# A change to a kernel

A Trainium2 kernel in raw Bass. Each change is traced through the code before it is run; then its result is given, and at the end why.

## The inputs

From the reference program:

~~~python
kernel_name = 'mk_sandwich_d1_jaxref_r8_cef3d3'
~~~

The reference program's inputs, by name, type and shape:

~~~text
L0_attn_u: float32 [16, 256, 128]
L0_attn_k: float32 [128, 1024]
L0_attn_skip: float32 [128]
L0_ffn_ew: float32 [6, 3]
L0_ffn_act_w: float32 [6]
L0_ffn_We: float32 [20, 128, 128]
L0_ffn_be: float32 [20, 128]
L0_ffn_Wq: float32 [6, 128, 128]
L0_ffn_Wk: float32 [6, 128, 128]
L0_ffn_Wv: float32 [6, 128, 128]
L0_ffn_Wo: float32 [6, 128, 128]
L0_ffn_ln_g: float32 [128]
L0_ffn_ln_b: float32 [128]
~~~

## The kernel

This version passes the check below. Parts that the changes do not touch are left out, as marked.

~~~python
import numpy as np
import concourse.bass as bass
from concourse import mybir
from contextlib import ExitStack
F32 = mybir.dt.float32
BF16 = mybir.dt.bfloat16
ALU = mybir.AluOpType
ACT = mybir.ActivationFunctionType
AX = mybir.AxisListType
P = 128
D = 128
BATCH, SEQ = 16, 256
TILES = SEQ // P
HEADS, DH = 8, 16
NODES, MAX_PREV = 6, 5
GROUP = 4
GROUPS = BATCH // GROUP
GT = GROUP * TILES
DFT = 2 * P
UNITS = NODES * BATCH
PAIRS = 7
STACK = PAIRS * DH
SHIFT = 3
HALF = HEADS // 2
LAST_STEP = UNITS + 3
BEFORE_SECOND_LAST, BEFORE_LAST, IN_LAST, BEHIND = range(4)
SLOTS = 4
def edges():
    lind, out = 0, []
    for c in range(NODES):
        nsrc = min(c + 1, MAX_PREV)
        first = c - nsrc
        out.append(((c - 1, first, first + nsrc // 2), (lind + nsrc - 1, lind, lind + nsrc // 2)))
        lind += nsrc
    return out
EDGES = edges()
PLACE = {-1: 0, 0: 1, 1: 2, 2: 3, 3: 4, 4: 4, 5: 0}
PLACES = 5
def transforms():
    n = np.arange(DFT)[:, None]
    f = np.arange(P)[None, :]
    re = np.cos(2 * np.pi * n * f / DFT)
    im = -np.sin(2 * np.pi * n * f / DFT)
# ... lines 44 to 53 left out
MATS = 10
RE0, IM0, RN0, RE1, IM1, RN1, IN0, INV_R, NEG_R, INV_I = range(MATS)
class Step:
    def __init__(self, base, reg=None):
        self.base, self.reg = base, reg
    def back(self, lag):
        return Step(self.base - lag, self.reg)
    @property
    def exists(self):
        return self.reg is not None or 0 <= self.base < UNITS
    def count(self, mult, add=0, per=1):
        value = mult * (self.base // per) + add
        return value if self.reg is None else self.reg * (4 * mult // per) + value
def build(nc, u, k, skip, ew, act_w, We, be, Wq, Wk, Wv, Wo, ln_g, ln_b, dft, out):
    ctx = ExitStack()
    with ctx:
        def sb(name, shape, dt=F32):
            return ctx.enter_context(nc.sbuf_tensor(name, shape, dt))
        def sem(name):
            return ctx.enter_context(nc.semaphore(name))
        node = sb("node", [P, PLACES, BATCH * SEQ])
        x1 = sb("x1", [P, GROUPS, GT * D])
        w_q = sb("w_q", [P, NODES, D])
        w_qh = sb("w_qh", [P, NODES, D])
# ... lines 78 to 91 left out
        scratch = nc.dram_tensor("parts_scratch", (2, 2, 3, DH, HEADS, SEQ), BF16, kind="Internal").ap()
        prepare(nc, locals())
        attend(nc, locals())
class Norms:
    def __init__(self, nc, c, name, tiles, eps, exponent=None):
        sb = lambda n, s: c.enter_context(nc.sbuf_tensor(f"{name}_{n}", s, F32))
        sem = lambda n: c.enter_context(nc.semaphore(f"{name}_{n}"))
        self.nc, self.tiles, self.eps, self.exponent = nc, tiles, eps, exponent
        self.stats, self.mv = sb("stats", [P, 2, tiles, 6]), sb("mv", [P, 2, tiles, 2])
        self.var, self.root, self.inv, self.t, self.bias = (sb(n, [P, 2, tiles]) for n in ("var", "root", "inv", "t", "bias"))
        self.step = sem("step")
        self.var_ready = sem("var_ready")
        self.root_ready = sem("root_ready")
        self.inv_ready = sem("inv_ready")
        self.applied = sem("applied")
        self.steps = 0
    def link(self, dve, ins):
        self.steps += 1
        ins.then_inc(self.step, 1)
        dve.wait_ge(self.step, self.steps)
def row_variances(norm, dve, g, tile):
    nc, s, n = norm.nc, g % 2, norm.tiles
    if g >= 2:
        dve.wait_ge(norm.applied, n * (g - 1))
    for i in range(n):
        last = nc.vector.bn_stats(norm.stats[:, s, i, :], tile(i))
    norm.link(dve, last)
    for i in range(n):
        last = nc.vector.bn_aggr(norm.mv[:, s, i, :], norm.stats[:, s, i, :])
    norm.link(dve, last)
    nc.vector.tensor_scalar(norm.var[:, s], norm.mv[:, s, :, 1], norm.eps, None, ALU.add).then_inc(norm.var_ready, 1)
def row_roots(norm, act, g):
    act.wait_ge(norm.var_ready, g + 1)
    norm.nc.scalar.activation(norm.root[:, g % 2], norm.var[:, g % 2], ACT.Sqrt).then_inc(norm.root_ready, 1)
def row_scales(norm, dve, g):
    nc, s, link = norm.nc, g % 2, lambda i: norm.link(dve, i)
    inv, t = norm.inv[:, s], norm.t[:, s]
    dve.wait_ge(norm.root_ready, g + 1)
    link(nc.vector.reciprocal(inv, norm.root[:, s]))
    link(nc.vector.tensor_tensor(t, inv, inv, ALU.mult))
    link(nc.vector.tensor_tensor(t, t, norm.var[:, s], ALU.mult))
    link(nc.vector.tensor_scalar(t, t, -0.5, 1.5, ALU.mult, ALU.add))
    link(nc.vector.tensor_tensor(inv, inv, t, ALU.mult))
    nc.vector.scalar_tensor_tensor(out=norm.bias[:, s], in0=norm.mv[:, s, :, 0], scalar=-1.0, in1=inv,
                                   op0=ALU.mult, op1=ALU.mult).then_inc(norm.inv_ready, 1)
def row_powers(norm, pool, g):
    pool.wait_ge(norm.var_ready, g + 1)
    norm.nc.gpsimd.tensor_tensor(norm.inv[:, g % 2], norm.var[:, g % 2], norm.exponent[:, 0:norm.tiles], ALU.pow).then_inc(norm.root_ready, 1)
def row_biases(norm, dve, g):
    dve.wait_ge(norm.root_ready, g + 1)
    norm.nc.vector.scalar_tensor_tensor(out=norm.bias[:, g % 2], in0=norm.mv[:, g % 2, :, 0], scalar=-1.0, in1=norm.inv[:, g % 2],
                                        op0=ALU.mult, op1=ALU.mult).then_inc(norm.inv_ready, 1)
def apply_norm(norm, act, g, out, tile):
    act.wait_ge(norm.inv_ready, g + 1)
    s = g % 2
    for i in range(norm.tiles):
        norm.nc.scalar.activation(out(i), tile(i), ACT.Identity, scale=norm.inv[:, s, i:i + 1],
                                  bias=norm.bias[:, s, i:i + 1]).then_inc(norm.applied, 1)
def prepare(nc, v):
    k, skip, ew, act_w, We, be = v["k"], v["skip"], v["ew"], v["act_w"], v["We"], v["be"]
    w_q, w_qh, w_kh, w_v, w_o, b_q, b_k, b_v = (v[n] for n in ("w_q", "w_qh", "w_kh", "w_v", "w_o", "b_q", "b_k", "b_v"))
    ident, ident16, x1, node = v["ident"], v["ident16"], v["x1"], v["node"]
    FOLDS = 2 * NODES
    EDGE_COUNT = sum(min(c + 1, MAX_PREV) for c in range(NODES))
    CHUNK = FOLDS // GROUPS
    ROUNDS = GROUPS + 3
    ONES_FROM = STACK // 32 * 32
    with ExitStack() as c:
        sb = lambda n, s, dt=F32: c.enter_context(nc.sbuf_tensor(n, s, dt))
        sem = lambda n: c.enter_context(nc.semaphore(n))
# ... lines 162 to 183 left out
        bank = [c.enter_context(nc.psum_tensor(f"bank{i}", [P, 512], F32)) for i in range(8)]
# ... lines 185 to 198 left out
        x1g = x1[:, :, :].rearrange("p g (i d) -> p g i d", d=D)
        LOADED, SMALL = 16 * (3 * NODES + 4), 16 * 5
        def by_head(row):
            return row.rearrange("p o (h e) -> p e (o h)", h=HEADS)
        def by_width(row):
            return row.rearrange("p o (e h) -> p e (o h)", h=HEADS)
        def y_tile(g):
            return lambda i: y_bank[2 * (g % 2) + i // GROUP][:, (i % GROUP) * D:(i % GROUP + 1) * D]
        def turn_use(r, i):
            return 4 * min(r, GROUPS) + 2 * max(r - 3, 0) + i
        TERMS = [(0, 0, INV_R), (1, 1, NEG_R), (0, 1, INV_I), (1, 2, INV_I),
# ... lines 210 to 213 left out
        before = lambda g, share: sum(len(share(i)) for i in range(g))
        @block.sync
        def _(sp):
            sp.dma_start(k_in[:, :], k[:, 0:SEQ]).then_inc(k_loaded, 16)
            sp.dma_start(skip_in[:, :], skip.rearrange("(d o) -> d o", o=1)).then_inc(k_loaded, 16)
            for g in range(GROUPS):
                for t in range(TILES):
                    sp.dma_start(x1g[:, g, t * GROUP:(t + 1) * GROUP, :], xg[g, t]).then_inc(x_loaded[g], 16)
                if g == 0:
                    sp.dma_start(mats[:, :, :], v["dft"]).then_inc(mats_loaded, 16)
# ... lines 224 to 236 left out
            sp.dma_start(w_o[:, :, :], v["Wo"].rearrange("n d e -> d n e")).then_inc(loaded, 16)
        def products(eng, engine, g, mine, signal):
            eng.wait_ge(turn_read, turn_use(g, 4))
            if g >= 2:
                eng.wait_ge(y_written, 2 * (g - 1))
            of = lambda ap: ap.rearrange("p (b d) -> p b d", d=D)
            for n in mine:
                a, b, _ = TERMS[n]
                engine.tensor_tensor(of(prod[g % 2][:, n]), of(uf[:, g % 2, a]),
                                     coef[:, b:b + 1, :].to_broadcast([P, GROUP, D]), ALU.mult).then_inc(signal, 1)
        @block.gpsimd
        def _(pool):
            nc.gpsimd.memset(ident[:, :], 0.0).then_inc(zeroed, 1)
            nc.gpsimd.memset(ones[:, :], 1.0).then_inc(zeroed, 1)
            pool.wait_ge(zeroed, 2)
            nc.gpsimd.affine_select(out=ident[:, :], in_=ident[:, :], compare_op=ALU.not_equal, fill=1.0, base=0,
                                    pattern=[[-1, P]], channel_multiplier=1).then_inc(ident_ready, 1)
            pool.wait_ge(ident_ready, 1)
            nc.gpsimd.tensor_copy(ident16[:, :], ident[:, :]).then_inc(done, 1)
            nc.gpsimd.memset(v["zeros"][:, :], 0.0).then_inc(filled, 1)
            nc.gpsimd.memset(v["minus_half"][:, :], -0.5).then_inc(filled, 1)
            for i in range(SLOTS):
                nc.gpsimd.memset(v["values"][i][:, :, :, DH:2 * DH], 1.0).then_inc(filled, 1)
            pool.wait_ge(filled, 2 + SLOTS)
            for i in range(SLOTS):
                nc.gpsimd.memset(v["ks"][i][ONES_FROM:STACK + SHIFT, :, :], 1.0).then_inc(filled, 1)
            pool.wait_ge(filled, 2 + 2 * SLOTS)
            pool.wait_ge(coef_ready, 2)
            for g in range(GROUPS):
                products(pool, nc.gpsimd, g, on_pool(g), prod_pool)
        def turn_weights(dve):
            dve.wait_ge(loaded, LOADED)
            for n in range(NODES):
                nc.vector.tensor_copy(by_width(w_kv[:, 2 * n:2 * n + 1, :]), by_head(w_k_in[:, n:n + 1, :])).then_inc(wk_turned, 1)
            for n in range(NODES):
                nc.vector.tensor_scalar(by_width(w_qh[:, n:n + 1, :]), by_head(w_q_in[:, n:n + 1, :]), float(DH) ** -0.5, None,
                                        ALU.mult).then_inc(done, 1)
        def scale_biases(dve):
# ... lines 275 to 285 left out
            for n in range(NODES):
                nc.vector.tensor_scalar(b_rep[:, n, :], ones[:, :], b_kv[:, 2 * n + 1:2 * n + 2], None, ALU.mult).then_inc(rep_ready, 1)
        def scale_weights(dve):
            for n in range(NODES):
                nc.vector.tensor_scalar(w_q[:, n, :], w_q[:, n, :], ew_b[:, 3 * n:3 * n + 1], None, ALU.mult).then_inc(done, 1)
                nc.vector.tensor_scalar(w_o[:, n, :], w_o[:, n, :], act_b[:, n:n + 1], None, ALU.mult).then_inc(done, 1)
        @block.vector
        def _(dve):
            dve.wait_ge(k_loaded, 32)
            nc.vector.tensor_tensor(k_in[:, 0:1], k_in[:, 0:1], skip_in[:, :], ALU.add).then_inc(skip_added, 1)
            dve.wait_ge(kt_written, 1)
            nc.vector.tensor_copy(k_t[:, :, :], fold_in[:, 0:TILES * D].rearrange("p (t d) -> p t d", t=TILES)).then_inc(kt_ready, 1)
# ... lines 298 to 308 left out
            for r in range(1, ROUNDS - 1):
# ... lines 310 to 326 left out
                if r >= 2:
                    g = r - 2
                    dve.wait_ge(n_y.applied, GT * (g + 1))
                    nc.vector.tensor_tensor(x1g[:, g], x1g[:, g], ny[:, g % 2], ALU.add).then_inc(x1_added, 1)
                    dve.wait_ge(x1_added, g + 1)
                    row_variances(n_1, dve, g, tiles(x1g, g))
# ... lines 333 to 338 left out
        def _(act):
            def norm_x(g):
                if g >= 2:
                    act.wait_ge(turn_written, turn_use(g - 2, 4))
                apply_norm(n_x, act, g, tiles(un, g % 2), tiles(x1g, g))
            def spectra(g, part):
                for i in part:
                    use = turn_use(g, i)
                    act.wait_ge(turn_written, use + 1)
                    if g >= 2 and i == 0:
                        act.wait_ge(prod_pool, before(g - 1, on_pool))
                        act.wait_ge(prod_dve, before(g - 1, on_dve))
                    nc.scalar.copy(uf[:, g % 2, i], turn_bank[use % 2][:, :]).then_inc(turn_read, 1)
# ... lines 352 to 354 left out
            for r in range(ROUNDS):
# ... lines 356 to 386 left out
                if 2 <= r < 2 + GROUPS:
                    row_roots(n_1, act, r - 2)
                    if r >= 4:
                        act.wait_ge(turn_written, turn_use(r - 1, (4 if r - 1 < GROUPS else 0) + 2))
                    apply_norm(n_1, act, r - 2, tiles(n1, r % 2), tiles(x1g, r - 2))
        @block.tensor
        def _(pe):
            pe.wait_ge(ident_ready, 1)
            pe.wait_ge(skip_added, 1)
            for t in range(TILES):
                last = nc.tensor.transpose(fold_in[:, t * D:(t + 1) * D], k_in[:, t * P:(t + 1) * P], ident[:, :])
            last.then_inc(kt_written, 1)
            pe.wait_ge(mats_loaded, 16)
            pe.wait_ge(kt_ready, 1)
            for j in range(3):
                nc.tensor.matmul(y_bank[0][:, j * D:(j + 1) * D], mats[:, RE0 + j, :], k_t[:, 0, :], start=True, stop=True)
            for j in range(3):
                nc.tensor.matmul(y_bank[1][:, j * D:(j + 1) * D], mats[:, RE0 + j, :], k_t[:, 1, :], start=True, stop=False)
                last = nc.tensor.matmul(y_bank[1][:, j * D:(j + 1) * D], mats[:, RE1 + j, :], k_t[:, 0, :], start=False, stop=True)
            last.then_inc(spectra_written, 1)
            for r in range(ROUNDS):
                folds = range(CHUNK * (r - 2), CHUNK * (r - 1)) if 2 <= r < 2 + GROUPS else ()
                if folds:
# ... lines 410 to 413 left out
                    for i in folds:
                        last = nc.tensor.transpose(fold_in[:, (i % CHUNK) * D:(i % CHUNK + 1) * D], we_kv[:, i, :], ident[:, :])
                    last.then_inc(t_written, 1)
                if 2 <= r < 2 + GROUPS:
                    g = r - 2
                    if g >= 2:
                        pe.wait_ge(n_y.applied, GT * (g - 1))
                    for t, (first, end) in enumerate(((0, 4), (4, 12))):
                        pool_share = len([n for n in on_pool(g) if n < end])
                        pe.wait_ge(prod_pool, before(g, on_pool) + pool_share)
                        pe.wait_ge(prod_dve, before(g, on_dve) + end - pool_share)
                        for n in range(first, end):
                            last = nc.tensor.matmul(y_bank[2 * (g % 2) + t][:, :], mats[:, TERMS[n][2], :], prod[g % 2][:, n],
                                                    start=(n == first), stop=(n == end - 1))
                        last.then_inc(y_written, 1)
                if r < GROUPS:
                    for i in range(4):
                        t, m, use = i // 2, (RE0, IN0)[i % 2], turn_use(r, i)
                        pe.wait_ge(n_x.applied, GT * r + GROUP * (t + 1))
                        if use >= 2:
                            pe.wait_ge(turn_read, use - 1)
# ... lines 435 to 440 left out
                if r >= 3:
                    g = r - 3
                    pe.wait_ge(n_1.applied, GT * (g + 1))
                    for i in range(2):
                        use = turn_use(r, (4 if r < GROUPS else 0) + i)
                        pe.wait_ge(turn_read, use - 1)
                        for b in range(2):
                            for t in range(TILES):
                                col = (b * TILES + t) * P
                                last = nc.tensor.transpose(turn_bank[use % 2][:, col:col + P],
                                                           n1[:, g % 2, t * GROUP + 2 * i + b, :], ident[:, :])
                        last.then_inc(turn_written, 1)
                if folds:
                    if r == 2:
# ... lines 455 to 459 left out
                    for i in folds:
                        last = nc.tensor.matmul(fold_out[:, (i % CHUNK) * D:(i % CHUNK + 1) * D], we_t[:, i % CHUNK, :], w_kv[:, i, :],
                                                start=True, stop=True)
                    last.then_inc(w_written, 1)
                if r == ROUNDS - 2:
                    pe.wait_ge(bkv_ready, FOLDS)
                    pe.wait_ge(rep_ready, NODES)
                    for n in range(4):
                        last = nc.tensor.matmul(fold_in[:, n * D:(n + 1) * D], b_rep[:, n, :], w_kv[:, 2 * n + 1, :], start=True, stop=True)
                    last.then_inc(bias_written, 1)
                    pe.wait_ge(w_drained, FOLDS)
                    for n in range(NODES):
                        nc.tensor.matmul(fold_out[:, 2 * D + n:2 * D + n + 1], w_kv[:, 2 * n, :], b_kv[:, 2 * n:2 * n + 1], start=True, stop=True)
                    for n in range(4, NODES):
                        last = nc.tensor.matmul(fold_out[:, (n - 4) * D:(n - 3) * D], b_rep[:, n, :], w_kv[:, 2 * n + 1, :], start=True, stop=True)
                    last.then_inc(bias_written, 1)
def attend(nc, v):
    node, ident, ident16 = v["node"], v["ident"], v["ident16"]
    w_q, w_qh, w_kh, w_v, w_o, b_q, b_k, b_v = (v[n] for n in ("w_q", "w_qh", "w_kh", "w_v", "w_o", "b_q", "b_k", "b_v"))
    scratch, ks, values, zeros = v["scratch"], v["ks"], v["values"], v["zeros"]
    DELAY = 2
    with ExitStack() as c:
        sb = lambda n, s, dt=F32: c.enter_context(nc.sbuf_tensor(n, s, dt))
        ps = lambda n, s, dt=F32: c.enter_context(nc.psum_tensor(n, s, dt))
        sem = lambda n: c.enter_context(nc.semaphore(n))
# ... lines 485 to 501 left out
        JOBS = {"q": 0, "k": 0, "m1": 3, "v": 0, "t1": 4, "qh": 0, "m0": 2, "t2": 4, "o": 4}
        ORDER = list(JOBS)
# ... lines 504 to 515 left out
        TENSOR = {"qh": 0, "k": 1}
        def bank_free(eng, job, s):
            at = ORDER.index(job)
            for back in range(3, 1000, 3):
                steps, other = 0, at - back
                while other < 0:
                    other, steps = other + len(ORDER), steps + 1
                unit = s.back(steps + JOBS[ORDER[other]])
                if unit.exists and not (unit.reg is None and unit.base >= UNITS):
                    eng.wait_ge(drained[ORDER[other]], unit.count(1, 1))
                    return
                if s.base - steps < 0 and s.reg is None:
                    return
        def columns(c_, unit):
            b = Step(unit.base - BATCH * c_, unit.reg)
            return b.count(SEQ)
        def at(place, c_, unit):
            start = columns(c_, unit)
            if isinstance(start, int):
                return node[:, place, start:start + SEQ]
            return node[:, place, bass.ds(start, SEQ)]
# ... lines 537 to 556 left out
        def pe_scores(pe, u, h):
            q_, k_ = qs[u.base % SLOTS], ks[u.base % SLOTS]
            if h == 0:
                pe.wait_ge(stacked["qh"][u.base % 2], u.count(32, 32, per=2))
                pe.wait_ge(stacked["k"][u.base % 2], u.count(48, 48, per=2))
            n = u.count(8, h - 1)
            if u.reg is not None or u.base * 8 + h >= 2:
                pe.wait_ge(a_drained, n)
            for t in range(TILES):
                ins = nc.tensor.matmul(bank_a[h % 2][:, t * SEQ:(t + 1) * SEQ], q_[0:STACK, h, t * P:(t + 1) * P],
                                       k_[0:STACK, h, :], start=True, stop=True)
            ins.then_inc(a_written, 1)
        def pe_shifted(pe, u, h):
            q_, k_ = qs[u.base % SLOTS], ks[u.base % SLOTS]
            if h % HALF == 0:
                pe.wait_ge(max_stacked[h // HALF], u.count(16, 16))
            if u.reg is not None or u.base * 8 + h >= 2:
                pe.wait_ge(exp_done, u.count(8, h - 1))
            for t in range(TILES):
                ins = nc.tensor.matmul(bank_b[h % 2][:, t * SEQ:(t + 1) * SEQ], k_[:, h, t * P:(t + 1) * P], q_[:, h, :],
                                       start=True, stop=True)
            ins.then_inc(b_written, 1)
        def pe_values(pe, u, half, key_tiles):
            if key_tiles[0] == 0:
                if half == 0 and (u.reg is not None or u.base >= 1):
                    pe.wait_ge(ctx_drained, u.count(1))
                pe.wait_ge(drained["v"], u.count(1, 1))
# ... lines 584 to 592 left out
        def pe_shift_rows(pe, s, half):
            job = f"m{half}"
            u = s.back(JOBS[job])
            bank_free(pe, job, s)
            pe.wait_ge(max_ready[half], u.count(1, 1))
            n = SHIFT * HALF * TILES
            nc.tensor.transpose(bank_j[ORDER.index(job) % 3].bitcast(BF16)[0:n, 0:P],
                                max_parts[:, half].rearrange("p s m -> p (s m)"), ident16[:, :]).then_inc(written[job], 1)
        def pe_context(pe, job, s, c_):
# ... lines 602 to 608 left out
                        n = 2 * t + half
                        ins = nc.tensor.transpose(b[:, n * P:(n + 1) * P], ctx_t[:, half, t * P:(t + 1) * P], ident[:, :])
            elif job == "t2":
                pe.wait_ge(drained["t1"], u.count(1, 1))
                for t in range(TILES):
                    ins = nc.tensor.transpose(b[:, t * P:(t + 1) * P], ctx_n[:, t].rearrange("p h e -> p (h e)"), ident[:, :])
            else:
                pe.wait_ge(drained["t2"], u.count(1, 1))
                ins = nc.tensor.matmul(b[:, 0:SEQ], w_o[:, c_, :], ctx_nt[:, :], start=True, stop=True)
            ins.then_inc(written[job], 1)
        def second(s, h):
            return (s.back(3), h - DELAY) if h >= DELAY else (s.back(4), h - DELAY + HEADS)
        def pe_step(pe, s, cs):
            p, a, b, e = s, s.back(2), s.back(3), s.back(4)
            for h in range(HEADS):
                if h == 4 and s.reg is None and s.base == LAST_STEP:
                    pe_last(pe, IN_LAST)
                if a.exists:
                    pe_scores(pe, a, h)
                u, head = second(s, h)
                if u.exists:
                    pe_shifted(pe, u, head)
                if h == 0 and p.exists:
                    pe_projection(pe, "q", s, cs[0])
                if h == 1:
                    if p.exists:
                        pe_projection(pe, "k", s, cs[0])
                    if b.exists:
                        pe_shift_rows(pe, s, 1)
                if h == 2 and e.exists:
                    pe_values(pe, e, 1, (0, 1))
                if h == 3 and p.exists:
                    pe_projection(pe, "v", s, cs[0])
                if h == 4 and e.exists:
                    pe_context(pe, "t1", s, cs[4])
                if h == 5:
                    if p.exists:
                        pe_projection(pe, "qh", s, cs[0])
                    if a.exists:
                        pe_shift_rows(pe, s, 0)
                if h == 6:
                    if e.exists:
                        pe_context(pe, "t2", s, cs[4])
                    if b.exists:
                        pe_values(pe, b, 0, (0,))
                if h == 7:
                    if b.exists:
                        pe_values(pe, b, 0, (1,))
                    if e.exists:
                        pe_context(pe, "o", s, cs[4])
        def act_exp(act, u, h):
            act.wait_ge(b_written, u.count(8, h + 1))
            if u.reg is not None or u.base >= 1:
                act.wait_ge(pv_done, u.count(2, h // HALF - 1))
            nc.scalar.activation(probs[:, h, :], bank_b[h % 2][:, :], ACT.Exp).then_inc(exp_done, 1)
        def act_hi(act, job, u, c_):
            act.wait_ge(written[job], u.count(1, 1))
            if u.reg is not None or u.base >= 1:
                act.wait_ge(saved[job], u.count(16))
            src = bank_j[ORDER.index(job) % 3][:, 0:SEQ]
            dst = parts[TENSOR[job]][:, 0, :]
            if job == "k":
                ins = nc.scalar.activation(dst, src, ACT.Identity, bias=b_k[:, c_:c_ + 1])
            else:
                ins = nc.scalar.activation(dst, src, ACT.Copy)
            ins.then_inc(hi_ready[job], 1)
        def act_shift_rows(act, u, half):
            job = f"m{half}"
            act.wait_ge(written[job], u.count(1, 1))
            if u.reg is not None or u.base >= 1:
                act.wait_ge(max_stacked[half], u.count(16))
            nc.scalar.copy(max_rows[half][:, :], bank_j[ORDER.index(job) % 3].bitcast(BF16)[0:SHIFT * HALF * TILES, 0:P]
                           ).then_inc(drained[job], 1)
        def act_step(act, s, cs):
            p, a, b, e = s, s.back(2), s.back(3), s.back(4)
            for h in range(HEADS):
                if h == 3 and e.exists:
                    act.wait_ge(pv_done, e.count(2, 2))
                    if s.reg is not None or e.base >= 1:
                        act.wait_ge(written["t1"], e.count(1))
                    nc.scalar.copy(ctx_t[:, :, :].rearrange("p a q -> p (a q)"), bank_c[:, :]).then_inc(ctx_drained, 1)
                u, head = second(s, h)
                if u.exists:
                    act_exp(act, u, head)
                if h == 0 and p.exists:
                    act.wait_ge(written["q"], p.count(1, 1))
                    nc.scalar.activation(at(PLACE[cs[0]], cs[0], p), bank_j[ORDER.index("q") % 3][:, 0:SEQ], ACT.Identity,
                                         bias=b_q[:, cs[0]:cs[0] + 1]).then_inc(drained["q"], 1)
                if h == 1:
                    if p.exists:
                        act_hi(act, "k", p, cs[0])
                    if b.exists:
                        act_shift_rows(act, b, 1)
                if h == 2 and b.exists:
                    send_shift_rows(act, b, 1)
                if h == 5:
                    if p.exists:
                        act_hi(act, "qh", p, cs[0])
                    if a.exists:
                        act_shift_rows(act, a, 0)
                if h == 6:
                    if a.exists:
                        send_shift_rows(act, a, 0)
                    if e.exists:
                        act.wait_ge(written["t2"], e.count(1, 1))
                        if s.reg is not None or e.base >= 1:
                            act.wait_ge(written["o"], e.count(1))
                        nc.scalar.copy(ctx_nt[:, :], bank_j[ORDER.index("t2") % 3][:, 0:SEQ]).then_inc(drained["t2"], 1)
        def dve_max(dve, u, h):
            dve.wait_ge(a_written, u.count(8, h + 1))
            if h % HALF == 0 and (u.reg is not None or u.base >= 1):
                dve.wait_ge(max_ready[h // HALF], u.count(1))
            nc.vector.tensor_reduce(neg_max[:, h // HALF, (h % HALF) * TILES:(h % HALF + 1) * TILES],
                                    bank_a[h % 2][:, :].rearrange("p (t k) -> p t k", t=TILES), axis=AX.X, op=ALU.max,
                                    negate=True).then_inc(a_drained, 1)
        def dve_rest(dve, job, u, c_):
            dve.wait_ge(hi_ready[job], u.count(1, 1))
            if u.reg is not None or u.base >= 1:
                dve.wait_ge(lo_ready[job], u.count(1))
            src = bank_j[ORDER.index(job) % 3][:, 0:SEQ]
            dst, hi = rest[TENSOR[job]][:, :], parts[TENSOR[job]][:, 0, :]
            if job == "k":
                ins = nc.vector.scalar_tensor_tensor(out=dst, in0=src, scalar=b_k[:, c_:c_ + 1], in1=hi, op0=ALU.add, op1=ALU.subtract)
            else:
                ins = nc.vector.tensor_tensor(dst, src, hi, ALU.subtract)
            ins.then_inc(drained[job], 1)
        def dve_step(dve, s, cs):
            p, a, b, e = s, s.back(2), s.back(3), s.back(4)
            for h in range(HEADS):
                if h == 5 and s.reg is None and s.base == LAST_STEP:
                    dve_last(dve, IN_LAST)
                if a.exists:
                    dve_max(dve, a, h)
                if h == 1 and p.exists:
                    dve_rest(dve, "k", p, cs[0])
                if h == 4 and e.exists:
                    dve.wait_ge(written["t1"], e.count(1, 1))
                    t1 = bank_j[ORDER.index("t1") % 3][:, :].rearrange("p (m w) -> p m w", w=2 * DH)
                    nc.vector.reciprocal(recip[:, :].rearrange("p (m o) -> p m o", o=1), t1[:, :, DH:DH + 1]).then_inc(recip_ready, 1)
                    dve.wait_ge(recip_ready, e.count(1, 1))
                    if s.reg is not None or e.base >= 1:
                        dve.wait_ge(written["t2"], e.count(1))
                    nc.vector.tensor_tensor(ctx_n[:, :, :, :].rearrange("p t h e -> p (t h) e"), t1[:, :, 0:DH],
                                            recip[:, :].rearrange("p (m o) -> p m o", o=1).to_broadcast([P, TILES * HEADS, DH]),
                                            ALU.mult).then_inc(drained["t1"], 1)
                if h == 5 and p.exists:
                    dve_rest(dve, "qh", p, cs[0])
                if h == 3 and p.exists:
                    dve.wait_ge(written["v"], p.count(1, 1))
                    if s.reg is not None or p.base >= SLOTS:
                        dve.wait_ge(pv_done, p.count(2, -2 * SLOTS + 2))
                    src = bank_j[ORDER.index("v") % 3][:, 0:SEQ].rearrange("p (t h e) -> p t h e", t=TILES, h=HEADS)
                    bias = b_v[:, cs[0]:cs[0] + 1, :].rearrange("p o (h e) -> p o h e", h=HEADS)
                    for t in range(TILES):
                        ins = nc.vector.tensor_tensor(values[p.base % SLOTS][:, t, :, 0:DH], src[:, t], bias[:, 0], ALU.add)
                    ins.then_inc(drained["v"], 1)
                if h == 7 and e.exists:
                    dve.wait_ge(written["o"], e.count(1, 1))
                    dst = at(PLACE[cs[4]], cs[4], e)
                    nc.vector.tensor_tensor(dst, bank_j[ORDER.index("o") % 3][:, 0:SEQ], dst, ALU.add).then_inc(drained["o"], 1)
        def pool_split(pool, job, u):
            t = TENSOR[job]
            pool.wait_ge(drained[job], u.count(1, 1))
            nc.gpsimd.tensor_tensor(parts[t][:, 1, :], rest[t][:, :], zeros[:, :], ALU.add).then_inc(mid_ready[job], 1)
            pool.wait_ge(mid_ready[job], u.count(1, 1))
            nc.gpsimd.tensor_tensor(parts[t][:, 2, :], rest[t][:, :], parts[t][:, 1, :], ALU.subtract).then_inc(lo_ready[job], 1)
        def pool_split_max(pool, u, half):
            pool.wait_ge(a_drained, u.count(8, HALF * (half + 1)))
            if u.reg is not None or u.base >= 1:
                pool.wait_ge(written[f"m{half}"], u.count(1))
            m = max_parts[:, half]
            n = 6 * half
            nc.gpsimd.tensor_tensor(m[:, 0], neg_max[:, half], zeros[:, 0:HALF * TILES], ALU.add).then_inc(max_step, 1)
            pool.wait_ge(max_step, u.count(6, 3 * half + 1))
            nc.gpsimd.tensor_tensor(max_rest[:, half], neg_max[:, half], m[:, 0], ALU.subtract).then_inc(max_step, 1)
            pool.wait_ge(max_step, u.count(6, 3 * half + 2))
            nc.gpsimd.tensor_tensor(m[:, 1], max_rest[:, half], zeros[:, 0:HALF * TILES], ALU.add).then_inc(max_step, 1)
            pool.wait_ge(max_step, u.count(6, 3 * half + 3))
            nc.gpsimd.tensor_tensor(m[:, 2], max_rest[:, half], m[:, 1], ALU.subtract).then_inc(max_ready[half], 1)
        def pool_step(pool, s, cs):
            p, a = s, s.back(2)
            if p.exists:
                c_ = cs[0]
                v_from = EDGES[c_][0][2]
                if v_from >= 0:
                    pool.wait_ge(drained["o"], p.back(BATCH * (c_ - v_from)).count(1, 1))
                if s.reg is not None or p.base >= 2:
                    pool.wait_ge(written["v"], p.count(1, -1))
                nc.gpsimd.tensor_tensor(v_src[p.base % 2][:, :], at(PLACE[v_from], c_, p), zeros[:, :], ALU.add).then_inc(src_ready, 1)
                pool_split(pool, "k", p)
            if a.exists:
                pool_split_max(pool, a, 0)
            if p.exists:
                pool_split(pool, "qh", p)
            if a.exists:
                pool_split_max(pool, a, 1)
        def sp_save(sp, job, u):
            t = TENSOR[job]
            sp.wait_ge(lo_ready[job], u.count(1, 1))
            dst = scratch[u.base % 2, t]
            sp.dma_start(dst.rearrange("s e h q -> (e h) s q"), parts[t][:, :, :]).then_inc(saved[job], 16)
        def sp_stack(sp, job, u):
# ... lines 811 to 814 left out
            if job == "qh":
                chunks = [(2, src.rearrange("s e f -> (s e) f")), (1, src[0:1])]
            else:
                chunks = [(3, src[0:1]), (3, src[1:2]), (1, src[2:3])]
            row = 0
            for times, part in chunks:
                rows = times * (DH if job == "k" or times == 1 else 3 * DH)
                if job == "qh" and times == 2:
                    part = part.rearrange("(o r) f -> o r f", o=1)
                part = part.to_broadcast([times, part.shape[1], HEADS * SEQ])
                sp.dma_start(dst[row:row + rows, :, :].rearrange("r h q -> r (h q)"), part).then_inc(stacked[job][u.base % 2], 16)
                row += rows
        def send_shift_rows(eng, u, half):
            eng.wait_ge(drained[f"m{half}"], u.count(1, 1))
            dst = qs[u.base % SLOTS][STACK:STACK + SHIFT, HALF * half:HALF * (half + 1), :]
            eng.dma_start(dst.rearrange("s h (t q) -> s (h t) q", t=TILES), max_rows[half][:, :]).then_inc(max_stacked[half], 16)
        def sp_step(sp, s, cs):
            p = s
            if p.exists:
                sp_save(sp, "k", p)
                sp_stack(sp, "k", p)
                sp_save(sp, "qh", p)
                sp_stack(sp, "qh", p)
        pe_last, act_last, pool_last, dve_last, sp_last = last_norms(
            nc, c, v, PLACE[1], (bank_a, bank_b), a_drained, exp_done, drained["o"])
        def run(eng, step, last):
            for c_ in range(NODES + 1):
                first = 8 if c_ == 0 else 4
                for j in range(first if c_ < NODES else 4):
                    s = Step(BATCH * c_ + j)
                    if s.base == LAST_STEP - 1:
                        last(eng, BEFORE_SECOND_LAST)
                    if s.base == LAST_STEP:
                        last(eng, BEFORE_LAST)
                    step(eng, s, [min(max(s.base - lag, 0) // BATCH, NODES - 1) for lag in range(5)])
                if c_ < NODES:
                    with eng.Fori(0, (BATCH - first) // 4) as it:
                        for j in range(4):
                            step(eng, Step(BATCH * c_ + first + j, it), [c_] * 5)
            last(eng, BEHIND)
        block = c.enter_context(nc.Block())
        @block.gpsimd
        def _(pool):
            run(pool, pool_step, pool_last)
        @block.scalar
        def _(act):
            run(act, act_step, act_last)
        @block.vector
        def _(dve):
            run(dve, dve_step, dve_last)
        @block.tensor
        def _(pe):
            run(pe, pe_step, pe_last)
        @block.sync
        def _(sp):
            run(sp, sp_step, sp_last)
def last_norms(nc, c, v, place, banks, scores_read, exps_done, node_ready):
    node, ident, x1, gain, offset = v["node"], v["ident"], v["x1"], v["gain"], v["offset"]
    sem = lambda n: c.enter_context(nc.semaphore(n))
    z, o = [node[:, place, 2 * GT * D * i:2 * GT * D * (i + 1)].rearrange("p (s n d) -> p s n d", s=2, n=GT) for i in range(2)]
    n_a, n_b = Norms(nc, c, "na", GT, 1e-6, v["minus_half"]), Norms(nc, c, "nb", GT, 1e-5, v["minus_half"])
    turned, gained, offset_added = sem("turned"), sem("gained"), sem("offset_added")
    o_ready, last_ready, stored = sem("o_ready"), sem("last_ready"), [sem(f"stored{g}") for g in range(GROUPS)]
    og = v["out"].rearrange("(g b) (t l) d -> g t l b d", b=GROUP, t=TILES)
    x1g = x1[:, :, :].rearrange("p g (i d) -> p g i d", d=D)
    last_node = node[:, PLACE[NODES - 1], :].rearrange("p (g b t l) -> p g b t l", g=GROUPS, b=GROUP, t=TILES)
    spread = lambda a: a[:, :].rearrange("p (o d) -> p o d", o=1).to_broadcast([P, GT, D])
    tiles = lambda a, s: lambda i: a[:, s, i, :]
    PAIR = [0, 0, 1, 0]
    def turned_tile(g):
        return lambda i: banks[PAIR[g]][i // GROUP][:, (i % GROUP) * D:(i % GROUP + 1) * D]
    def pe_turn(pe, g):
        pe.wait_ge(node_ready, BATCH * (NODES - 1) + GROUP * (g + 1))
        if g == 0:
            pe.wait_ge(scores_read, HEADS * UNITS)
        elif g == 2:
            pe.wait_ge(exps_done, HEADS * UNITS)
        else:
            pe.wait_ge(n_a.applied, GT * (1 if g == 1 else 2))
        for i in range(GT):
            last = nc.tensor.transpose(turned_tile(g)(i), last_node[:, g, i % GROUP, i // GROUP, :], ident[:, :])
        last.then_inc(turned, 1)
    def dve_measure(dve, g):
        dve.wait_ge(turned, g + 1)
        row_variances(n_a, dve, g, turned_tile(g))
    def dve_gain(dve, g):
        dve.wait_ge(n_a.applied, GT * (g + 1))
        nc.vector.tensor_tensor(z[:, g % 2], z[:, g % 2], spread(gain), ALU.mult).then_inc(gained, 1)
    def dve_rest(dve):
        for g in range(1, GROUPS + 1):
            if g < GROUPS:
                dve_measure(dve, g)
                row_biases(n_a, dve, g)
            dve.wait_ge(offset_added, g)
            row_variances(n_b, dve, g - 1, tiles(z, (g - 1) % 2))
            if g < GROUPS:
                dve_gain(dve, g)
            row_biases(n_b, dve, g - 1)
        b = GROUPS - 1
        for t in range(TILES):
            part = slice(t * GROUP, (t + 1) * GROUP)
            dve.wait_ge(n_b.applied, GT * b + GROUP * (t + 1))
            nc.vector.tensor_tensor(o[:, b % 2, part], o[:, b % 2, part], x1g[:, b, part], ALU.add).then_inc(last_ready, 1)
    def act_normed(act, g):
        if g >= 2:
            act.wait_ge(n_b.applied, GT * (g - 1))
        apply_norm(n_a, act, g, tiles(z, g % 2), turned_tile(g))
    def act_rest(act):
        for g in range(1, GROUPS + 1):
            if g < GROUPS:
                act_normed(act, g)
            b = g - 1
            if b >= 2:
                act.wait_ge(stored[b - 2], 16 * TILES)
            apply_norm(n_b, act, b, tiles(o, b % 2), tiles(z, b % 2))
    def pool_offset(pool, g):
        pool.wait_ge(gained, g + 1)
        nc.gpsimd.tensor_tensor(z[:, g % 2], z[:, g % 2], spread(offset), ALU.add).then_inc(offset_added, 1)
    def pool_rest(pool):
        for g in range(1, GROUPS + 1):
            if g < GROUPS:
                row_powers(n_a, pool, g)
            if g >= 2:
                b = g - 2
                pool.wait_ge(n_b.applied, GT * (b + 1))
                nc.gpsimd.tensor_tensor(o[:, b % 2], o[:, b % 2], x1g[:, b], ALU.add).then_inc(o_ready, 1)
            row_powers(n_b, pool, g - 1)
            if g < GROUPS:
                pool_offset(pool, g)
    def store(sp):
        for g in range(GROUPS):
            for t in range(TILES):
                if g < GROUPS - 1:
                    sp.wait_ge(o_ready, g + 1)
                else:
                    sp.wait_ge(last_ready, t + 1)
                sp.dma_start(og[g, t], o[:, g % 2, t * GROUP:(t + 1) * GROUP, :]).then_inc(stored[g], 16)
        for g in range(GROUPS):
            sp.wait_ge(stored[g], 16 * TILES)
    def pe_last(pe, moment):
        if moment == BEFORE_SECOND_LAST:
            pe_turn(pe, 0)
        if moment == IN_LAST:
            pe_turn(pe, 1)
        if moment == BEHIND:
            pe_turn(pe, 2)
            pe_turn(pe, 3)
    def dve_last(dve, moment):
        if moment == BEFORE_SECOND_LAST:
            dve_measure(dve, 0)
        if moment == BEFORE_LAST:
            row_biases(n_a, dve, 0)
        if moment == IN_LAST:
            dve_gain(dve, 0)
        if moment == BEHIND:
            dve_rest(dve)
    def act_last(act, moment):
        if moment == BEFORE_LAST:
            act_normed(act, 0)
        if moment == BEHIND:
            act_rest(act)
    def pool_last(pool, moment):
        if moment == BEFORE_SECOND_LAST:
            row_powers(n_a, pool, 0)
        if moment == BEFORE_LAST:
            pool_offset(pool, 0)
        if moment == BEHIND:
            pool_rest(pool)
    def sp_last(sp, moment):
        if moment == BEHIND:
            store(sp)
    return pe_last, act_last, pool_last, dve_last, sp_last
_INS = ["L0_attn_u", "L0_attn_k", "L0_attn_skip", "L0_ffn_ew", "L0_ffn_act_w", "L0_ffn_We", "L0_ffn_be",
        "L0_ffn_Wq", "L0_ffn_Wk", "L0_ffn_Wv", "L0_ffn_Wo", "L0_ffn_ln_g", "L0_ffn_ln_b"]
def kernel(**inputs):
    import concourse.bacc as bacc
    from concourse.bass_utils import run_bass_kernel_spmd
    nc = bacc.Bacc("TRN2", target_bir_lowering=False, num_devices=1)
    arrays, args = {}, []
    for name in _INS:
        a = np.ascontiguousarray(inputs[name])
        arrays[f"in_{name}"] = a
        args.append(nc.dram_tensor(f"in_{name}", a.shape, mybir.dt.from_np(a.dtype), kind="ExternalInput").ap())
    arrays["in_dft"] = transforms()
    args.append(nc.dram_tensor("in_dft", arrays["in_dft"].shape, F32, kind="ExternalInput").ap())
    args.append(nc.dram_tensor("out_0", (BATCH, SEQ, D), F32, kind="ExternalOutput").ap())
# ... lines 1001 to 1004 left out
~~~

## The check

Each version is built for the chip and then run in the instruction-level simulator with its race detector on. The run must end, and the outputs must be finite and agree with the reference within bounds. A version can fail by a data race, a semaphore race, a deadlock, NaN or inf, wrong values, a read of memory that it has not written, or a refusal by the build. The simulator fills memory that was never written with NaN and refuses most reads of bytes that still belong to an earlier tile.

## Change 1, to the kernel above

~~~diff
--- before.py
+++ after.py
@@ -23,7 +23,7 @@
 SHIFT = 3
 HALF = HEADS // 2
 LAST_STEP = UNITS + 3
-BEFORE_SECOND_LAST, BEFORE_LAST, IN_LAST, BEHIND = range(4)
+BEHIND = (LAST_STEP + 1, 0)
 SLOTS = 4
 def edges():
     lind, out = 0, []
@@ -621,8 +621,8 @@
         def pe_step(pe, s, cs):
             p, a, b, e = s, s.back(2), s.back(3), s.back(4)
             for h in range(HEADS):
-                if h == 4 and s.reg is None and s.base == LAST_STEP:
-                    pe_last(pe, IN_LAST)
+                if s.reg is None:
+                    pe_last(pe, (s.base, h))
                 if a.exists:
                     pe_scores(pe, a, h)
                 u, head = second(s, h)
@@ -682,6 +682,8 @@
         def act_step(act, s, cs):
             p, a, b, e = s, s.back(2), s.back(3), s.back(4)
             for h in range(HEADS):
+                if s.reg is None:
+                    act_last(act, (s.base, h))
                 if h == 3 and e.exists:
                     act.wait_ge(pv_done, e.count(2, 2))
                     if s.reg is not None or e.base >= 1:
@@ -735,8 +737,8 @@
         def dve_step(dve, s, cs):
             p, a, b, e = s, s.back(2), s.back(3), s.back(4)
             for h in range(HEADS):
-                if h == 5 and s.reg is None and s.base == LAST_STEP:
-                    dve_last(dve, IN_LAST)
+                if s.reg is None:
+                    dve_last(dve, (s.base, h))
                 if a.exists:
                     dve_max(dve, a, h)
                 if h == 1 and p.exists:
@@ -787,6 +789,8 @@
             nc.gpsimd.tensor_tensor(m[:, 2], max_rest[:, half], m[:, 1], ALU.subtract).then_inc(max_ready[half], 1)
         def pool_step(pool, s, cs):
             p, a = s, s.back(2)
+            if s.reg is None:
+                pool_last(pool, (s.base, 0))
             if p.exists:
                 c_ = cs[0]
                 v_from = EDGES[c_][0][2]
@@ -842,10 +846,6 @@
                 first = 8 if c_ == 0 else 4
                 for j in range(first if c_ < NODES else 4):
                     s = Step(BATCH * c_ + j)
-                    if s.base == LAST_STEP - 1:
-                        last(eng, BEFORE_SECOND_LAST)
-                    if s.base == LAST_STEP:
-                        last(eng, BEFORE_LAST)
                     step(eng, s, [min(max(s.base - lag, 0) // BATCH, NODES - 1) for lag in range(5)])
                 if c_ < NODES:
                     with eng.Fori(0, (BATCH - first) // 4) as it:
@@ -874,7 +874,7 @@
     z, o = [node[:, place, 2 * GT * D * i:2 * GT * D * (i + 1)].rearrange("p (s n d) -> p s n d", s=2, n=GT) for i in range(2)]
     n_a, n_b = Norms(nc, c, "na", GT, 1e-6, v["minus_half"]), Norms(nc, c, "nb", GT, 1e-5, v["minus_half"])
     turned, gained, offset_added = sem("turned"), sem("gained"), sem("offset_added")
-    o_ready, last_ready, stored = sem("o_ready"), sem("last_ready"), [sem(f"stored{g}") for g in range(GROUPS)]
+    o_ready, stored = [sem(f"o_ready{t}") for t in range(TILES)], [sem(f"stored{g}") for g in range(GROUPS)]
     og = v["out"].rearrange("(g b) (t l) d -> g t l b d", b=GROUP, t=TILES)
     x1g = x1[:, :, :].rearrange("p g (i d) -> p g i d", d=D)
     last_node = node[:, PLACE[NODES - 1], :].rearrange("p (g b t l) -> p g b t l", g=GROUPS, b=GROUP, t=TILES)
@@ -900,26 +900,30 @@
     def dve_gain(dve, g):
         dve.wait_ge(n_a.applied, GT * (g + 1))
         nc.vector.tensor_tensor(z[:, g % 2], z[:, g % 2], spread(gain), ALU.mult).then_inc(gained, 1)
-    def dve_rest(dve):
+    def add_half(engine, eng, g, t, signal):
+        part = slice(t * GROUP, (t + 1) * GROUP)
+        eng.wait_ge(n_b.applied, GT * g + GROUP * (t + 1))
+        engine.tensor_tensor(o[:, g % 2, part], o[:, g % 2, part], x1g[:, g, part], ALU.add).then_inc(signal, 1)
+    def dve_behind(dve):
         for g in range(1, GROUPS + 1):
             if g < GROUPS:
-                dve_measure(dve, g)
                 row_biases(n_a, dve, g)
             dve.wait_ge(offset_added, g)
             row_variances(n_b, dve, g - 1, tiles(z, (g - 1) % 2))
             if g < GROUPS:
                 dve_gain(dve, g)
+            if g + 1 < GROUPS:
+                dve_measure(dve, g + 1)
             row_biases(n_b, dve, g - 1)
-        b = GROUPS - 1
-        for t in range(TILES):
-            part = slice(t * GROUP, (t + 1) * GROUP)
-            dve.wait_ge(n_b.applied, GT * b + GROUP * (t + 1))
-            nc.vector.tensor_tensor(o[:, b % 2, part], o[:, b % 2, part], x1g[:, b, part], ALU.add).then_inc(last_ready, 1)
+            if g >= 2:
+                add_half(nc.vector, dve, g - 2, 1, o_ready[1])
+        for g in (GROUPS - 2, GROUPS - 1):
+            add_half(nc.vector, dve, g, 1, o_ready[1])
     def act_normed(act, g):
         if g >= 2:
             act.wait_ge(n_b.applied, GT * (g - 1))
         apply_norm(n_a, act, g, tiles(z, g % 2), turned_tile(g))
-    def act_rest(act):
+    def act_behind(act):
         for g in range(1, GROUPS + 1):
             if g < GROUPS:
                 act_normed(act, g)
@@ -930,56 +934,56 @@
     def pool_offset(pool, g):
         pool.wait_ge(gained, g + 1)
         nc.gpsimd.tensor_tensor(z[:, g % 2], z[:, g % 2], spread(offset), ALU.add).then_inc(offset_added, 1)
-    def pool_rest(pool):
+    def pool_behind(pool):
+        row_powers(n_a, pool, 1)
         for g in range(1, GROUPS + 1):
-            if g < GROUPS:
-                row_powers(n_a, pool, g)
-            if g >= 2:
-                b = g - 2
-                pool.wait_ge(n_b.applied, GT * (b + 1))
-                nc.gpsimd.tensor_tensor(o[:, b % 2], o[:, b % 2], x1g[:, b], ALU.add).then_inc(o_ready, 1)
             row_powers(n_b, pool, g - 1)
             if g < GROUPS:
                 pool_offset(pool, g)
+            if g + 1 < GROUPS:
+                row_powers(n_a, pool, g + 1)
+            if g >= 2:
+                add_half(nc.gpsimd, pool, g - 2, 0, o_ready[0])
+        for g in (GROUPS - 2, GROUPS - 1):
+            add_half(nc.gpsimd, pool, g, 0, o_ready[0])
     def store(sp):
         for g in range(GROUPS):
             for t in range(TILES):
-                if g < GROUPS - 1:
-                    sp.wait_ge(o_ready, g + 1)
-                else:
-                    sp.wait_ge(last_ready, t + 1)
+                sp.wait_ge(o_ready[t], g + 1)
                 sp.dma_start(og[g, t], o[:, g % 2, t * GROUP:(t + 1) * GROUP, :]).then_inc(stored[g], 16)
         for g in range(GROUPS):
             sp.wait_ge(stored[g], 16 * TILES)
     def pe_last(pe, moment):
-        if moment == BEFORE_SECOND_LAST:
+        if moment == (LAST_STEP - 1, 0):
             pe_turn(pe, 0)
-        if moment == IN_LAST:
+        if moment == (LAST_STEP, 5):
             pe_turn(pe, 1)
         if moment == BEHIND:
             pe_turn(pe, 2)
             pe_turn(pe, 3)
     def dve_last(dve, moment):
-        if moment == BEFORE_SECOND_LAST:
+        if moment == (LAST_STEP - 1, 0):
             dve_measure(dve, 0)
-        if moment == BEFORE_LAST:
+        if moment == (LAST_STEP - 1, 7):
             row_biases(n_a, dve, 0)
-        if moment == IN_LAST:
+        if moment == (LAST_STEP, 4):
             dve_gain(dve, 0)
+        if moment == (LAST_STEP, 5):
+            dve_measure(dve, 1)
         if moment == BEHIND:
-            dve_rest(dve)
+            dve_behind(dve)
     def act_last(act, moment):
-        if moment == BEFORE_LAST:
+        if moment == (LAST_STEP, 2):
             act_normed(act, 0)
         if moment == BEHIND:
-            act_rest(act)
+            act_behind(act)
     def pool_last(pool, moment):
-        if moment == BEFORE_SECOND_LAST:
+        if moment == (LAST_STEP - 1, 0):
             row_powers(n_a, pool, 0)
-        if moment == BEFORE_LAST:
+        if moment == (LAST_STEP, 0):
             pool_offset(pool, 0)
         if moment == BEHIND:
-            pool_rest(pool)
+            pool_behind(pool)
     def sp_last(sp, moment):
         if moment == BEHIND:
             store(sp)
~~~

### Trace

1. The hunks, in diff order.
   - `BEHIND = (LAST_STEP + 1, 0)` replaces the four moment names. With UNITS = 96, LAST_STEP = 99 and BEHIND = (100, 0).
   - `pe_step`, `act_step` and `dve_step` call `*_last` with `(s.base, h)` for each h when `s.reg is None`; `pool_step` calls it once with `(s.base, 0)`.
   - `run` loses its two `last(...)` calls before steps 98 and 99.
   - `o_ready` becomes a list of two semaphores and `last_ready` goes.
   - `add_half` is new: it adds x1 into one half of `o[:, g % 2]`.
   - `dve_behind`, `act_behind` and `pool_behind` replace the rest functions. The final addition is split between DVE (t = 1) and Pool (t = 0), and `dve_measure` and `row_powers` move earlier.
   - `store` waits on `o_ready[t]` at g + 1.
   - `*_last` get new moments.

2. Moments. Unrolled steps are 0..7, 16c..16c+3 and 96..99. Can a tuple fire twice, or BEHIND fire inside a step? Base 100 never occurs, so BEHIND fires only from `last(eng, BEHIND)` at the end of `run`. (98, h) and (99, h) occur once each. `pe_last` and its siblings are bound in `attend` before any `run` call, so the closures resolve. `sp_step` makes no call, and SP needs only BEHIND.

3. Steps 98 and 99: can the new positions form a cycle?
   - PE (98,0): `pe_turn(pe, 0)` waits `node_ready` >= 84 and `scores_read` >= 768. Unit 95's scores were issued in step 97.
   - DVE (98,0): measure 0 waits `turned` >= 1. Pool (98,0): `row_powers(n_a, pool, 0)` waits `var_ready` >= 1; Pool has no other work in step 98, as units 98 and 96 do not exist.
   - DVE (98,7): `row_biases` waits `root_ready` >= 1, which Pool supplies.
   - ACT (99,2): `act_normed(act, 0)` waits `inv_ready` >= 1. It follows `act_exp` of unit 95 heads 6 and 7, which PE feeds at h = 0 and 1.
   - DVE (99,4): `dve_gain` waits `n_a.applied` >= 8, then the t1 work follows. PE at h = 4 issues t1 after `ctx_drained` from ACT h = 3, behind ACT h = 2. Nothing there needs DVE's gain.
   - PE (99,5): `pe_turn(pe, 1)` waits `n_a.applied` >= 8 and `node_ready` >= 88. DVE (99,5) measure 1 waits `turned` >= 2. PE's t2 at h = 6 waits `drained["t1"]`, already issued by DVE at h = 4. No cycle.

4. Bank_a under `pe_turn(1)`: does it overwrite bytes still being read? Group 0's tile is read by bn_stats (before `var_ready`) and by `apply_norm(n_a, act, 0, ...)`. The wait `GT * (1 if g == 1 else 2)` = 8 covers all eight applications, and the statistics precede those through `inv_ready`. Measure 1 and ACT's read of group 1 come after `turned` = 2. Closed.

5. z, in place 2. The last reader of node 1 as an edge source in `EDGES` is V of node 4 (first = -1, -1 + 2 = 1), long before step 99. z[:, 0] is written by ACT, then DVE after `applied`, then Pool after `gained`. Group 2 rewrites it after `n_b.applied` >= 8. That closes the buffer z.

6. The tail chain, for a deadlock.
   - DVE g=1: biases n_a 1 (Pool's first `row_powers(n_a, pool, 1)`), `offset_added` >= 1, variances n_b 0, gain 1 (`n_a.applied` >= 16, from ACT's first act), measure 2 (`turned` >= 3, `n_a.applied` >= 8), biases n_b 0.
   - Pool g=1: powers n_b 0, offset 1 (`gained` >= 2), powers n_a 2 (`var_ready` >= 3). The order agrees with DVE's.
   - g=2: DVE biases n_a 2, variances n_b 1, gain 2, measure 3, biases n_b 1, then `add_half` of group 0. Pool powers n_b 1, offset 2, powers n_a 3, `add_half` of group 0.
   - ACT at b = 2 waits `stored[0]` >= 32; SP can store group 0 once both `o_ready[t]` reach 1. At b = 3 it waits `stored[1]`, and both adds of group 1 occur at g=3. No cycle appears.

7. How many additions does each group get? In `pool_behind`, `for g in range(1, GROUPS + 1):` with GROUPS = 16 // 4 = 4 gives g = 1, 2, 3, 4. The line `if g >= 2: add_half(nc.gpsimd, pool, g - 2, 0, o_ready[0])` issues groups 0, 1, 2. Then `for g in (GROUPS - 2, GROUPS - 1):` issues groups 2 and 3. The sequence is 0, 1, 2, 2, 3: five increments on `o_ready[0]`. `dve_behind` has the same bounds and guard, so `o_ready[1]` gets 0, 1, 2, 2, 3 as well.

   Is any guard present that drops the g = 4 trip? In both functions the only guards on the add are `g >= 2`; `g < GROUPS` and `g + 1 < GROUPS` cover other lines. Group 2 is therefore added twice.

8. What orders the second addition of group 2 against its store? SP waits `sp.wait_ge(o_ready[t], g + 1)` = 3 for group 2, met by the first addition. It then starts the DMA reading `o[:, 0, part]`. The second `add_half` waits only `n_b.applied` >= 8*2 + 4*(t+1) = 20 or 24, already satisfied, and writes the same bytes `o[:, 0, part]`. Nothing makes it wait for `stored[2]`, and nothing makes the DMA wait for it. The DMA read and the engine write are unordered, on Pool's half and on DVE's half alike.

9. Group 3: SP waits `o_ready[t]` >= 4. The fourth increment is the second addition of group 2; group 3's is the fifth. So the store of `o[:, 1, part]` may start while group 3's addition writes it. It can even start before ACT's `apply_norm(n_b, act, 3, ...)` has filled it, since the fourth increment needs only `n_b.applied` of 20 or 24, short of 28 or 32. This is a second unordered pair.

10. Semaphores: `o_ready[0]` is raised only by Pool and `o_ready[1]` only by DVE, each in queue order, so no two engines can meet one wait. That is not a semaphore race. The second addition also reads what the first wrote on the same engine with no wait between; the Trainium skill on VectorE says its drain does not make such a read-after-write safe, so that adds a further hazard on DVE.

11. Remaining places. `add_half` operands are float32 SBUF slices of [P, 4, 128], and neither `o` nor `x1` lies in PSUM, so Pool may take them. `stored[g]` still receives 2 * 16.

12. Weighing. The chain runs to the end, so no hang is expected. Group 2 gets x1 twice, and the values stored would be timing-dependent for groups 2 and 3. The conflicting accesses of steps 8 and 9 have no ordering on any schedule, so the race detector should meet them before the output comparison. The forecast is a data race on `o` between the stores and the repeated additions.

Verdict before the run: it fails with a data race (chance of passing: 3 in 100).

### Result

The version failed with a data race.

~~~text
RaceCondition: Single-core race (core 0)
READ(node) without proper synchronization with prior op WRITE(node) which is Pool instruction #1304, but this READ is only synchronized with Pool instructions through #1301.
Prior Instruction I-3400 :  PL TensorTensor wait:S[nb_applied]>=20 out=[dt.float32@node_set+10240:[[20480, 128], [1, 512]]] in=[dt.float32@node_set+10240:[[20480, 128], [1, 512]], dt.float32@x1_set+2048:[[4096, 128], [1, 512]]] op=AluOpType.add  update:S[o_ready0]++1
Current Instruction I-3402 :  PL TensorTensor wait:S[nb_applied]>=20 out=[dt.float32@node_set+10240:[[20480, 128], [1, 512]]] in=[dt.float32@node_set+10240:[[20480, 128], [1, 512]], dt.float32@x1_set+2048:[[4096, 128], [1, 512]]] op=AluOpType.add  update:S[o_ready0]++1
~~~

## Trying a fix

Step 7 found it, and step 10's same-engine hazard fired on Pool: I-3400 and I-3402 both wait `nb_applied` >= 20 and rewrite `o[:, 0, 0:4]` at 10240. Each tail must add group 3 only, on DVE too; the loop's g = 4 trip keeps group 2.

~~~diff
--- before.py
+++ after.py
@@ -918,6 +918,5 @@
             if g >= 2:
                 add_half(nc.vector, dve, g - 2, 1, o_ready[1])
-        for g in (GROUPS - 2, GROUPS - 1):
-            add_half(nc.vector, dve, g, 1, o_ready[1])
+        add_half(nc.vector, dve, GROUPS - 1, 1, o_ready[1])
     def act_normed(act, g):
         if g >= 2:
@@ -945,6 +944,5 @@
             if g >= 2:
                 add_half(nc.gpsimd, pool, g - 2, 0, o_ready[0])
-        for g in (GROUPS - 2, GROUPS - 1):
-            add_half(nc.gpsimd, pool, g, 0, o_ready[0])
+        add_half(nc.gpsimd, pool, GROUPS - 1, 0, o_ready[0])
     def store(sp):
         for g in range(GROUPS):
~~~

Each engine now adds groups 0, 1, 2, 3 once, so `o_ready[t]` reaches g + 1 exactly with group g's addition, and each store follows its own half. ACT's `stored[1]` wait is met by the additions of the g = 3 trip, before the tail. The remaining risk is a fault in the moved moments of steps 98 and 99 that this race hid; their waits trace through without a cycle, so a pass is likely. Chance of passing: 93 in 100.

The patched version passed the check.

The pass confirms, in the simulator, that one addition of each group per engine clears the reported Pool pair and shows no further fault behind it; the patched version was not run on a chip. It cures the fault and gives up nothing: the split additions and the earlier measures stay. The DVE hunk mends the same slip, but no run reported that pair or tested either hunk alone.

## Why change 1 failed

The second `add_half` of group 2 reads bytes that the same engine's first one wrote, with no wait on that write between them. The race detector refuses this on Pool, and step 10 draws the hazard for DVE from the Trainium skill. Before the change, Pool's loop added groups 0 to 2 and DVE's tail group 3, each once, so no in-place repeat existed.

A chip could be harmed. By the code, the store of group 3 waits `o_ready[t]` >= 4, which the repeated add of group 2 supplies, so it can read unfinished bytes. Group 2 may also be stored with x1 twice (not run). The reported Pool pair uses identical partitions, so each core meets its own; the harm does not rest on it.

The trace in hindsight. Step 7 decided it. The pair reported is the in-place repeat on Pool, which step 10 raises as "reads what the first wrote on the same engine with no wait between", though it names only DVE for the hazard. Step 12 instead expected "a data race on `o` between the stores and the repeated additions", so the root was right and the first pair was not. The store pairs of steps 8 and 9 follow from the code but are not reported. The patched version has neither, since it adds group 2 once. Its pass settles, in the simulator, the doubts on moments, bank reuse and deadlock in steps 2 to 6.

To carry over. When a loop's tail is re-split into a guarded in-loop call plus a trailing loop, list the indices each issues on the first and last trips. A repeated index here is an unordered in-place update, and it shifts every later semaphore count.
